# Rescheduling the last attention tiles, their top-k rounds, exp and gathers across the expert groups

A Trainium2 kernel in raw Bass, reviewed for correctness before it was run.

## The reference

~~~python
import numpy as np
import jax
import jax.numpy as jnp
def _softmax(x, axis=-1):
    return jax.nn.softmax(x, axis=axis)
def _gelu(x):
    return jax.nn.gelu(x, approximate=True)
def _silu(x):
    return jax.nn.silu(x)
def _sigmoid(x):
    return jax.nn.sigmoid(x)
def _layernorm(x, axis=-1, eps=1e-05):
    m = jnp.mean(x, axis=axis, keepdims=True)
    v = jnp.var(x, axis=axis, keepdims=True)
    return (x - m) / jnp.sqrt(v + eps)
def _scatter_add(tgt, idx, src, axis=0):
    return tgt.at[idx].add(src)
def _segment_sum(src, seg, n):
    return jax.ops.segment_sum(src, seg, n)
kernel_name = 'mk_prb_d1_jaxref_r8_b5fa3d'
def setup_inputs(seed: int=0):
    np.random.seed(seed)
    _w = jnp.asarray
    def _L0_attn_setup():
        import jax, jax.numpy as jnp
        import numpy as np
        import math
        D = 256
        K = 64
        NUM_HEADS = 32
        HEAD_DIM = K // NUM_HEADS
        SPARSITY = 0.1
        LN_EPS = 1e-05
        key = jax.random.key(seed)
        ks = jax.random.split(key, 12)
        B, S = (1, 128)
        sc = 0.02
        inp = {'x': jax.random.normal(ks[0], (B, S, D), dtype=jnp.float32), 'gamma': jnp.ones((D,), jnp.float32), 'beta': jnp.zeros((D,), jnp.float32), 'W1': jax.random.normal(ks[1], (128, D), jnp.float32) * sc, 'b1': jnp.zeros((128,), jnp.float32), 'W2': jax.random.normal(ks[2], (64, 128), jnp.float32) * sc, 'b2': jnp.zeros((64,), jnp.float32), 'W3': jax.random.normal(ks[3], (1, 64), jnp.float32) * sc, 'b3': jnp.zeros((1,), jnp.float32), 'Wqkv': jax.random.normal(ks[4], (3 * K, D), jnp.float32) * sc, 'bqkv': jnp.zeros((3 * K,), jnp.float32), 'Wout': jax.random.normal(ks[5], (D, K), jnp.float32) * sc, 'bout': jnp.zeros((D,), jnp.float32)}
        return inp
    _L0_attn_in = _L0_attn_setup()
    def _L0_ffn_setup():
        import jax, jax.numpy as jnp
        import numpy as np
        B, S, D = (4, 512, 256)
        E, K, I, J = (8, 2, 176, 704)
        CAP_FACTOR = 1.25
        STD = 0.02
        def _moe_routed(x_flat, router, w_up_gate, w_down):
            T, d = x_flat.shape
            logits = jnp.einsum('td,de->te', x_flat, router)
            topk_logits, sel = jax.lax.top_k(logits, K)
            cw = jax.nn.softmax(topk_logits, axis=-1).astype(x_flat.dtype)
            C = int(np.ceil(T * K / E * CAP_FACTOR))
            e_flat = sel.reshape(-1)
            oh = jax.nn.one_hot(e_flat, E, dtype=jnp.int32)
            pos_all = jnp.cumsum(oh, axis=0) - oh
            pos = jnp.take_along_axis(pos_all, e_flat[:, None], axis=1)[:, 0]
            valid = pos < C
            safe_pos = jnp.where(valid, pos, C)
            tok = jnp.repeat(jnp.arange(T), K)
            buf = jnp.zeros((E, C, d), x_flat.dtype).at[e_flat, safe_pos].set(x_flat[tok], mode='drop')
            gate_up = jnp.einsum('ecd,edm->ecm', buf, w_up_gate)
            gate, up = jnp.split(gate_up, [I], axis=-1)
            h = jax.nn.silu(gate) * up
            out_buf = jnp.einsum('eci,eid->ecd', h, w_down)
            gathered = out_buf[e_flat, jnp.minimum(safe_pos, C - 1)]
            gathered = gathered * valid[:, None].astype(x_flat.dtype)
            w = cw.reshape(-1)
            y = jnp.zeros((T, d), x_flat.dtype).at[tok].add(w[:, None] * gathered)
            return y
        def _shared_mlp(x_flat, shared_w_up_gate, shared_w_down):
            gu = jnp.einsum('td,dm->tm', x_flat, shared_w_up_gate)
            gate, up = jnp.split(gu, [J], axis=-1)
            return jnp.einsum('tm,md->td', jax.nn.silu(gate) * up, shared_w_down)
        key = jax.random.key(seed)
        kx, kr, ku, kd, ksu, ksd = jax.random.split(key, 6)
        x = jax.random.normal(kx, (B, S, D), dtype=jnp.float32)
        router = STD * jax.random.truncated_normal(kr, -3, 3, (D, E), dtype=jnp.float32)
        w_up_gate = STD * jax.random.truncated_normal(ku, -3, 3, (E, D, 2 * I), dtype=jnp.float32)
        w_down = STD * jax.random.truncated_normal(kd, -3, 3, (E, I, D), dtype=jnp.float32)
        shared_w_up_gate = STD * jax.random.truncated_normal(ksu, -3, 3, (D, 2 * J), dtype=jnp.float32)
        shared_w_down = STD * jax.random.truncated_normal(ksd, -3, 3, (J, D), dtype=jnp.float32)
        return {'x': x, 'router': router, 'w_up_gate': w_up_gate, 'w_down': w_down, 'shared_w_up_gate': shared_w_up_gate, 'shared_w_down': shared_w_down}
    _L0_ffn_in = _L0_ffn_setup()
    _d = {'L0_attn_x': _L0_attn_in['x'], 'L0_attn_gamma': _L0_attn_in['gamma'], 'L0_attn_beta': _L0_attn_in['beta'], 'L0_attn_W1': _L0_attn_in['W1'], 'L0_attn_b1': _L0_attn_in['b1'], 'L0_attn_W2': _L0_attn_in['W2'], 'L0_attn_b2': _L0_attn_in['b2'], 'L0_attn_W3': _L0_attn_in['W3'], 'L0_attn_b3': _L0_attn_in['b3'], 'L0_attn_Wqkv': _L0_attn_in['Wqkv'], 'L0_attn_bqkv': _L0_attn_in['bqkv'], 'L0_attn_Wout': _L0_attn_in['Wout'], 'L0_attn_bout': _L0_attn_in['bout'], 'L0_ffn_router': _L0_ffn_in['router'], 'L0_ffn_w_up_gate': _L0_ffn_in['w_up_gate'], 'L0_ffn_w_down': _L0_ffn_in['w_down'], 'L0_ffn_shared_w_up_gate': _L0_ffn_in['shared_w_up_gate'], 'L0_ffn_shared_w_down': _L0_ffn_in['shared_w_down']}
    _x0 = _d['L0_attn_x']
    _d['L0_attn_x'] = jax.random.normal(jax.random.fold_in(jax.random.key(seed), 1), (16, 256, 256), dtype=_x0.dtype)
    del _x0
    return _d
def reference(L0_attn_x, L0_attn_gamma, L0_attn_beta, L0_attn_W1, L0_attn_b1, L0_attn_W2, L0_attn_b2, L0_attn_W3, L0_attn_b3, L0_attn_Wqkv, L0_attn_bqkv, L0_attn_Wout, L0_attn_bout, L0_ffn_router, L0_ffn_w_up_gate, L0_ffn_w_down, L0_ffn_shared_w_up_gate, L0_ffn_shared_w_down):
    def _L0_attn_ref(x, gamma, beta, W1, b1, W2, b2, W3, b3, Wqkv, bqkv, Wout, bout):
        import jax, jax.numpy as jnp
        import numpy as np
        import math
        D = 256
        K = 64
        NUM_HEADS = 32
        HEAD_DIM = K // NUM_HEADS
        SPARSITY = 0.1
        LN_EPS = 1e-05
        B, S, d = x.shape
        mu = jnp.mean(x, -1, keepdims=True)
        var = jnp.var(x, -1, keepdims=True)
        xn = (x - mu) * jax.lax.rsqrt(var + LN_EPS) * gamma + beta
        h = jnp.einsum('bsd,fd->bsf', xn, W1)
        pair = jax.nn.relu(h[:, :, None, :] - h[:, None, :, :] + b1)
        pair = jax.nn.relu(jnp.einsum('bijf,gf->bijg', pair, W2) + b2)
        sim = jnp.einsum('bijg,og->bijo', pair, W3)[..., 0] + b3[0]
        diag = jnp.arange(S)
        sim = sim.at[:, diag, diag].set(0.0)
        k_sparse = max(1, int(S * SPARSITY))
        _, top_idx = jax.lax.top_k(sim, k_sparse)
        mask = jnp.full((B, S, S), -jnp.inf, dtype=x.dtype)
        bidx = jnp.arange(B)[:, None, None]
        iidx = jnp.arange(S)[None, :, None]
        mask = mask.at[bidx, iidx, top_idx].set(0.0)
        qkv = jnp.einsum('bsd,ed->bse', xn, Wqkv) + bqkv
        q, k, v = jnp.split(qkv, 3, axis=-1)
        def heads(t):
            return t.reshape(B, S, NUM_HEADS, HEAD_DIM).transpose(0, 2, 1, 3)
        q, k, v = (heads(q), heads(k), heads(v))
        scores = jnp.einsum('bhid,bhjd->bhij', q, k) / math.sqrt(HEAD_DIM)
        scores = scores + mask[:, None, :, :]
        attn = jax.nn.softmax(scores, axis=-1)
        ao = jnp.einsum('bhij,bhjd->bhid', attn, v)
        ao = ao.transpose(0, 2, 1, 3).reshape(B, S, K)
        out = jnp.einsum('bsk,dk->bsd', ao, Wout) + bout
        return x + out
    def _L0_ffn_ref(x, router, w_up_gate, w_down, shared_w_up_gate, shared_w_down):
        import jax, jax.numpy as jnp
        import numpy as np
        B, S, D = (4, 512, 256)
        E, K, I, J = (8, 2, 176, 704)
        CAP_FACTOR = 1.25
        STD = 0.02
        def _moe_routed(x_flat, router, w_up_gate, w_down):
            T, d = x_flat.shape
            logits = jnp.einsum('td,de->te', x_flat, router)
            topk_logits, sel = jax.lax.top_k(logits, K)
            cw = jax.nn.softmax(topk_logits, axis=-1).astype(x_flat.dtype)
            C = int(np.ceil(T * K / E * CAP_FACTOR))
            e_flat = sel.reshape(-1)
            oh = jax.nn.one_hot(e_flat, E, dtype=jnp.int32)
            pos_all = jnp.cumsum(oh, axis=0) - oh
            pos = jnp.take_along_axis(pos_all, e_flat[:, None], axis=1)[:, 0]
            valid = pos < C
            safe_pos = jnp.where(valid, pos, C)
            tok = jnp.repeat(jnp.arange(T), K)
            buf = jnp.zeros((E, C, d), x_flat.dtype).at[e_flat, safe_pos].set(x_flat[tok], mode='drop')
            gate_up = jnp.einsum('ecd,edm->ecm', buf, w_up_gate)
            gate, up = jnp.split(gate_up, [I], axis=-1)
            h = jax.nn.silu(gate) * up
            out_buf = jnp.einsum('eci,eid->ecd', h, w_down)
            gathered = out_buf[e_flat, jnp.minimum(safe_pos, C - 1)]
            gathered = gathered * valid[:, None].astype(x_flat.dtype)
            w = cw.reshape(-1)
            y = jnp.zeros((T, d), x_flat.dtype).at[tok].add(w[:, None] * gathered)
            return y
        def _shared_mlp(x_flat, shared_w_up_gate, shared_w_down):
            gu = jnp.einsum('td,dm->tm', x_flat, shared_w_up_gate)
            gate, up = jnp.split(gu, [J], axis=-1)
            return jnp.einsum('tm,md->td', jax.nn.silu(gate) * up, shared_w_down)
        b, s, d = x.shape
        x_flat = x.reshape(b * s, d)
        routed = _moe_routed(x_flat, router, w_up_gate, w_down)
        shared = _shared_mlp(x_flat, shared_w_up_gate, shared_w_down)
        return (routed + shared).reshape(b, s, d)
    x = L0_attn_x
    xn = _layernorm(x, axis=-1)
    x = x + _L0_attn_ref(xn, L0_attn_gamma, L0_attn_beta, L0_attn_W1, L0_attn_b1, L0_attn_W2, L0_attn_b2, L0_attn_W3, L0_attn_b3, L0_attn_Wqkv, L0_attn_bqkv, L0_attn_Wout, L0_attn_bout) + _L0_ffn_ref(xn, L0_ffn_router, L0_ffn_w_up_gate, L0_ffn_w_down, L0_ffn_shared_w_up_gate, L0_ffn_shared_w_down)
    return x
_drawn_inputs = setup_inputs
def setup_inputs(seed=0):
    import zlib
    import numpy as np
    out = dict(_drawn_inputs(seed))
    spreads = {'L0_attn_gamma': (1.0, 0.6),
     'L0_attn_beta': (0.0, 0.8),
     'L0_attn_b1': (0.0, 0.8),
     'L0_attn_b2': (0.0, 0.8),
     'L0_attn_bqkv': (0.0, 0.8),
     'L0_attn_bout': (0.0, 0.734)}
    factors = {'L0_attn_W1': 8.0,
     'L0_attn_W2': 8.0,
     'L0_attn_W3': 8.0,
     'L0_attn_Wqkv': 8.0,
     'L0_attn_Wout': 5.594,
     'L0_ffn_router': 8.0,
     'L0_ffn_w_up_gate': 8.0,
     'L0_ffn_w_down': 8.0,
     'L0_ffn_shared_w_up_gate': 4.22,
     'L0_ffn_shared_w_down': 4.214}
    for name, (base, spread) in spreads.items():
        noise = np.random.default_rng([zlib.crc32(name.encode()), seed]).standard_normal(out[name].shape)
        drawn = base * np.exp(spread * noise) if base else spread * noise
        out[name] = jnp.asarray(drawn.astype(out[name].dtype))
    for name, factor in factors.items():
        out[name] = (out[name] * factor).astype(out[name].dtype)
    return out
~~~

## The kernel before

This version passed the check below.

Parts that the change does not touch are left out, as marked.

~~~python
import concourse.bass as bass
from concourse import mybir
from contextlib import ExitStack
def lsn_attention_moe_block(
    nc: bass.Bass,
    x_d: bass.AP,
    gamma_d: bass.AP,
    beta_d: bass.AP,
    w1t_d: bass.AP,
    b1_d: bass.AP,
    w2t_d: bass.AP,
    b2_d: bass.AP,
    w3_d: bass.AP,
    b3_d: bass.AP,
    wqkvt_d: bass.AP,
    bqkv_d: bass.AP,
    woutt_d: bass.AP,
    bout_d: bass.AP,
    router_d: bass.AP,
    wug_d: bass.AP,
    wdn_d: bass.AP,
    swug_d: bass.AP,
    swdn_d: bass.AP,
    out_d: bass.AP,
):
# ... lines 26 to 28 left out
    ALU = mybir.AluOpType
    ACT = mybir.ActivationFunctionType
    AX = mybir.AxisListType.X
    ds = bass.ds
    P = 128
    NB, S, D = x_d.shape
    DC = D // P
    NT = NB * S // P
    HALVES = S // P
    F1, G2 = w2t_d.shape
    KD = woutt_d.shape[0]
    HEADS, HD = 32, KD // 32
    TOPK = max(1, int(S * 0.1))
    ROUNDS = (TOPK + 7) // 8
    EPS = 1e-5
    SCALE = float(HD) ** -0.5
    E = router_d.shape[1]
    TOKENS = NB * S
    CAP = -(-TOKENS * 2 * 5 // (E * 4))
    SLOTS = E * CAP
    I = wdn_d.shape[1]
    TAIL = 64
    IM = I - TAIL
    J = swdn_d.shape[0]
    JC = (J - TAIL) // P
    LOWEST = -3.0e38
    UNIT = 4
    STEP_ROWS = 2 * UNIT
    STEPS = P // STEP_ROWS
    BSTEPS = HALVES * STEPS
# ... lines 59 to 61 left out
    NPE = CAP // P
    GPE = NPE // 2
    GB = 2 * GPE
    CT = 4
    NCH = NT // CT
    BEHIND = 3
    XE = 4
    RING = 4
    AHEAD = 2
    x_t = x_d.rearrange("b (h p) d -> p (b h) d", p=P)
    out_t = out_d.rearrange("b (h p) d -> p (b h) d", p=P)
    kv_dram = nc.dram_tensor("kv_rows", (TOKENS, 2 * KD), f32, kind="Internal").ap()
    slot_dram = nc.dram_tensor("slot_inputs", (SLOTS, D), f32, kind="Internal").ap()
    xn_dram = nc.dram_tensor("xn_rows", (P, TOKENS // P, D), f32, kind="Internal").ap()
    yslot_dram = nc.dram_tensor("slot_outputs", (SLOTS, D), f32, kind="Internal").ap()
    ctx = ExitStack()
    with ctx:
        def sb(name, shape, dt=f32):
            return ctx.enter_context(nc.sbuf_tensor(name, shape, dt))
        def sem(name):
            return ctx.enter_context(nc.semaphore(name))
# ... lines 83 to 101 left out
        ARENA = 39584
# ... lines 103 to 129 left out
        attn_base = taken[0]
        kvg = part(2 * TOPK * 2 * KD, 2, TOPK)
        prod_at = taken[0]
        prod = part(TOPK * KD, TOPK)
        taken[0] = prod_at
        pve = part(TOPK * (KD + HEADS), TOPK)
        sc = part(TOPK * HEADS, TOPK)
        z1 = part(S)
        z_both = part(HALVES * S, HALVES)
# ... lines 139 to 142 left out
        KEPT = ARENA - NT * D
# ... lines 144 to 171 left out
        bqkv = part(3 * KD)
        assert taken[0] <= attn_base + TOPK * 2 * KD
        taken[0] = attn_base + TOPK * 2 * KD
        logits = part(NT * E, NT)
        best = part(NT * E, NT)
# ... lines 177 to 190 left out
        valid = part(NT * 2, NT)
        assert taken[0] <= attn_base + 2 * TOPK * 2 * KD
        taken[0] = 0
        xe = [part(2 * D, 2) for _ in range(XE)]
# ... lines 195 to 225 left out
        ps = ctx.enter_context(nc.psum_tensor("ps", [P, 8, 512], f32))
# ... lines 227 to 285 left out
        idx_ready = sem("idx_ready")
        gathered = [sem(f"gathered{h}") for h in range(HALVES)]
        attn_step = sem("attn_step")
        exp_ready = sem("exp_ready")
        xe_loaded = [sem(f"xe_loaded{i}") for i in range(XE)]
        wug_loaded = [sem(f"wug_loaded{i}") for i in range(2)]
        wdn_loaded = [sem(f"wdn_loaded{i}") for i in range(2)]
        xn_spilled = sem("xn_spilled")
        we_high = [sem(f"we_high{i}") for i in range(2)]
        we_low = [sem(f"we_low{i}") for i in range(2)]
        xt_done = sem("xt_done")
        xt_high = sem("xt_high")
        xt_low = sem("xt_low")
        gu_done = sem("gu_done")
        silu_done = sem("silu_done")
        mul_done = sem("mul_done")
        h_high = sem("h_high")
        h_low = sem("h_low")
        down_done = sem("down_done")
        down_copied = sem("down_copied")
        y_stored = [sem(f"y_stored{i}") for i in range(2)]
        pads_zeroed = sem("pads_zeroed")
        swug_loaded = sem("swug_loaded")
        swdn_loaded = sem("swdn_loaded")
        sgu_done = sem("sgu_done")
        ssilu_done = sem("ssilu_done")
        smul_done = sem("smul_done")
        shigh_done = sem("shigh_done")
        slow_done = sem("slow_done")
        shared_high = sem("shared_high")
        shared_split = sem("shared_split")
        xT_high = sem("xT_high")
        xT_low = sem("xT_low")
        aoT_high = sem("aoT_high")
        aoT_low = sem("aoT_low")
        aoT_done = sem("aoT_done")
        sdown_done = sem("sdown_done")
        ys_gathered = [[sem(f"ys_gathered{i}{half}") for half in ("front", "back")] for i in range(2)]
        resid_loaded = sem("resid_loaded")
        resid_ready = sem("resid_ready")
        prep_step = sem("prep_step")
        out_ready = sem("out_ready")
        down_taken = sem("down_taken")
        out_stored = [sem(f"out_stored{i}") for i in range(2)]
        START = 1
        started = [*ln_step, logits_ready, logits_saved, t1_ready, t2_ready, xT1s_ready, xn2T_ready, h_saved, qkv_ready, qkv_saved, kv_stored,
                   xT1_kept]
        FIRST_CONSTS, LATE_CONSTS = 16 * (5 + 2 * DC), 16 * 7
        LN = [3 * HALVES + 2, 3 * HALVES + 1]
        TS = 3 * ROUNDS - 1
        FOLDS = (12, 6, 3, 2, 1)
        SUBBED, PV_DONE = 4, 5
        AS = PV_DONE + len(FOLDS) + 2
        MADE = 11 + HALVES
        LAG = 3
        GATHER_AT = 9
        PREP = 2 * CT
        SM = JC + 1
        SLOTS_S = NCH * SM
        GROUPS = BSTEPS // 2
        COPY, MOVE = 17, 20
        def dve_rows(s):
            return (6, 7, 6, 3, 3, 7, 5, 4, 5, 2, 7, 6, 2, 2, 3, 6)[s % STEPS]
        passed = {name: sem(f"{name}_passed") for name in ("dve", "pe", "pool")}
        def wait_alone(eng, name, what, value):
            eng.wait_ge(what, value)
            eng.sem_inc(passed[name], 1)
        UG_HIGH = {GPE * e - 3: e for e in range(1, E)}
        UG_LOW = {GPE * e - 2: e for e in range(1, E)}
        DN_HIGH = {GPE * e: e for e in range(1, E)}
        DN_LOW = {GPE * e + 1: e for e in range(1, E)}
        ALL = GB * (E // 2)
        EXP_AT = 0
        SWUG_HIGH, SWUG_LOW = {29: 0, 31: 1}, {32: 0, 34: 1}
        SWDN_HIGH, SWDN_LOW = 34, 37
        EXP_GROUP = {5: NT - 4, 23: NT - 3}
        TOKENS_HIGH, TOKENS_LOW = 36, 38
        EXP_SLOT = {10: NT - 2, 33: NT - 1}
        def expert_gate_up(i):
            return [(wug[i], *(h[:, :, :] for h in wug_r[i]))]
        def expert_down(i):
            return [(wdn[i][rows, m, :], *(h[rows, m, :] for h in wdn_r[i])) for m, rows in enumerate((slice(0, IM), slice(TAIL, 2 * TAIL)))]
        def expert_activations(g):
            return [(rows, sge[g % 3][rows, m, :], *(h[rows, m, :] for h in hTe_r[g % BEHIND]))
                    for m, rows in enumerate((slice(0, IM), slice(TAIL, 2 * TAIL)))]
        def slot_rows(m):
            return slice(0, P) if m < JC else slice(KD, KD + TAIL)
        def ps_heads():
            return ps[0:KD, 3, :]
        def ps_out(n, tiles=1):
            return ps[:, 4 + n:4 + n + tiles, 0:D]
        block = ctx.enter_context(nc.Block())
        @block.sync
        def _(sp):
            def load_x(b):
                sp.dma_start(xn1[:, ds(b * HALVES, HALVES), :], x_t[:, ds(b * HALVES, HALVES), :]).then_inc(x_loaded, 16)
            def load_const(dst, src, done):
                sp.dma_start(dst, src).then_inc(done, 16)
            load_x(0)
            for s in started:
                sp.sem_inc(s, START)
            load_const(router[:, :, :], router_d.rearrange("(c p) f -> p c f", p=P), first_loaded)
            load_const(w1t[:, :, :], w1t_d.rearrange("(c p) f -> p c f", p=P), first_loaded)
            for c in range(DC):
                load_const(gamma[:, c:c + 1], gamma_d[c * P:(c + 1) * P].rearrange("(p o) -> p o", o=1), first_loaded)
            for c in range(DC):
                load_const(beta[:, c:c + 1], beta_d[c * P:(c + 1) * P].rearrange("(p o) -> p o", o=1), first_loaded)
            sp.wait_ge(x_loaded, 16)
            load_x(1)
            load_const(wqkvt[:, :, :], wqkvt_d.rearrange("(c p) f -> p c f", p=P), first_loaded)
            load_const(b1[:, :], b1_d.rearrange("(p o) -> p o", o=1), first_loaded)
            load_const(bqkv[:, :], bqkv_d.partition_broadcast(P), first_loaded)
            load_const(w2t[:, :], w2t_d, late_loaded)
            sp.wait_ge(x_loaded, 32)
            load_x(2)
            load_const(b2[0:G2, :], b2_d.rearrange("(p o) -> p o", o=1), late_loaded)
            load_const(b2[G2:2 * G2, :], b2_d.rearrange("(p o) -> p o", o=1), late_loaded)
            load_const(b3[:, :], b3_d.partition_broadcast(P), late_loaded)
            load_const(bout[:, :], bout_d.partition_broadcast(P), late_loaded)
            sp.wait_ge(made, 1)
            load_const(w3win[0:G2, 32:33], w3_d.rearrange("o g -> g o"), late_loaded)
            load_const(w3win[G2:2 * G2, 33:34], w3_d.rearrange("o g -> g o"), late_loaded)
            LOADS = 4
            sp.wait_ge(x_loaded, 48)
            load_x(3)
            sp.wait_ge(made, 2)
            zv = slot_dram.rearrange("(k p n) d -> p k (n d)", k=NB, p=P)
            def store_batch(b):
                sp.dma_start(zv[:, ds(b, 1), :].rearrange("p k n -> p (k n)"), zeros).then_inc(slots_zeroed, 16)
                sp.wait_ge(ln_step[0], START + (b + 1) * LN[0])
                sp.dma_start(xn_dram[:, ds(b * HALVES, HALVES), :], xn1[:, ds(b * HALVES, HALVES), :]).then_inc(xn_spilled, 16)
                sp.wait_ge(qkv_saved, START + b * 2 + 2)
                sp.dma_start(kv_dram[ds(b * S, S), :].rearrange("(h p) n -> p h n", p=P), kvs)\
                  .then_inc(kv_stored, 16)
            with sp.Fori(0, NB - LOADS) as b:
                sp.wait_ge(x_loaded, b * 16 + 16 * LOADS)
                load_x(b + LOADS)
                store_batch(b)
            with sp.Fori(NB - LOADS, NB) as b:
                store_batch(b)
            sp.wait_ge(route_done, 1)
            sp.wait_ge(xn_spilled, 16 * NB)
            def stage(b):
                sp.dma_start(xstage[:, :, :], xn_dram[:, ds(b * HALVES, HALVES), :]).then_inc(staged, 16)
                sp.dma_start(istage[:, :], slot_put[:, ds(b * (HALVES * 2), HALVES * 2)]).then_inc(staged, 16)
            stage(0)
            with sp.Fori(1, NB) as b:
                sp.wait_ge(scattered, b * (16 * 2 * HALVES))
                stage(b)
            sp.wait_ge(batch_copied, NB)
            def expert_rows(dram, g):
# ... lines 437 to 456 left out
            SPLIT = 4
            SWUG_LOAD = 5
            SWDN_LOAD = SWUG_LOAD + 2 * DC * SPLIT
            WIDTH = 2 * J // SPLIT
# ... lines 461 to 510 left out
        def _(pool):
# ... lines 512 to 543 left out
            def scatter_batch(b, before=None):
                wait_alone(pool, "pool", staged, b * 32 + 32)
                for h in range(HALVES):
                    for k in range(2):
                        if before is not None:
                            pace(before, TOPK + 2 * h + k)
                        pool.indirect_dma_start(
                            out=slot_dram, out_offset=bass.IndirectOffsetOnAxis(ap=istage[:, 2 * h + k:2 * h + k + 1], axis=0),
                            in_=xstage[:, h, :], in_offset=None, bounds_check=SLOTS - 1, oob_is_err=False).then_inc(scattered, 16)
            held = {}
            def hold(what, count):
                if count > held.get(what.name, 0):
                    held[what.name] = count
                    wait_alone(pool, "pool", what, count)
            def gather_turn(t, r):
                if t == NT - 4:
                    return l2_done, NB * BSTEPS - BSTEPS + GATHER_AT + r * (BSTEPS - GATHER_AT) // TOPK
                if t == NT - 1 and r >= IN_GROUPS:
                    return sgu_done, 1 + (r - IN_GROUPS) // 2
                return gu_done, GATHER_GROUP[t] + r * 5 // 8
            def gather_tile(b, h, first, paced, rows=range(TOPK)):
                t = b * HALVES + h
                wait_alone(pool, "pool", idx_ready, t + 1)
                if not first:
                    wait_alone(pool, "pool", attn_step, (t - 2) * AS + PV_DONE)
                for r in rows:
                    if r and r < paced:
                        pace(b, h * (ROW - TOPK) + r)
                    if r >= paced and t >= NT - 4:
                        hold(*gather_turn(t, r))
                    pool.indirect_dma_start(
                        out=kvg[:, h, r, :], out_offset=None, in_=kv_dram,
                        in_offset=bass.IndirectOffsetOnAxis(ap=gidx[:, h, r:r + 1], axis=0)).then_inc(gathered[h], 16)
            def split_expert(parts, loaded, count, done):
                pool.wait_ge(loaded, count)
                for i, (raw, high, low) in enumerate(parts):
                    nc.gpsimd.tensor_copy(high, raw).then_inc(we_high[0], 1)
                    wait_alone(pool, "pool", we_high[0], done + (i + 1))
                    nc.gpsimd.tensor_tensor(low, raw, high.bitcast(f32), ALU.subtract).then_inc(we_low[0], 1)
                    wait_alone(pool, "pool", we_low[0], done + (i + 1))
            def zero_pads():
                pool.wait_ge(l2_done, NB * BSTEPS)
                for high, low in (*wdn_r, *hTe_r):
                    nc.gpsimd.memset(high[0:TAIL, 1, :].bitcast(f32), 0.0).then_inc(pads_zeroed, 1)
                    nc.gpsimd.memset(low[0:TAIL, 1, :].bitcast(f32), 0.0).then_inc(pads_zeroed, 1)
            def add_residual(c):
                pool.wait_ge(resid_loaded, (c + 1) * 32)
                if c >= 2:
                    pool.wait_ge(out_stored[c % 2], c // 2 * 32)
                nc.gpsimd.tensor_tensor(fin[c % 2], resid, xnb, ALU.add).then_inc(resid_ready, 1)
                pool.wait_ge(resid_ready, 2 * c + 1)
                nc.gpsimd.tensor_tensor(fin[c % 2], fin[c % 2], bout[:, :].unsqueeze(1).to_broadcast([P, CT, D]), ALU.add)\
                    .then_inc(resid_ready, 1)
            GATHER_GROUP = {NT - 3: 0, NT - 2: 16, NT - 1: 32}
            IN_GROUPS = 13
            EARLY = 5
            EVERY = 1
            ROW = HALVES * TOPK + 4
            for b in range(EARLY):
                scatter_batch(b)
            for h in range(HALVES):
                gather_tile(0, h, True, TOPK)
            with pool.Fori(1, NB - EARLY + 1) as b:
                gather_tile(b, 0, False, TOPK)
                scatter_batch(b + (EARLY - 1), b)
                gather_tile(b, 1, False, TOPK)
            with pool.Fori(NB - EARLY + 1, NB - 2) as b:
                for h in range(HALVES):
                    gather_tile(b, h, False, TOPK)
            gather_tile(NB - 2, 0, False, 0)
            wait_alone(pool, "pool", gathered[0], (NB - 1) * (16 * TOPK))
            split_expert(expert_gate_up(0), wug_loaded[0], 16, 0)
            split_expert(expert_down(0), wdn_loaded[0], 32, 1)
            zero_pads()
            gather_tile(NB - 2, 1, False, 0)
            gather_tile(NB - 1, 0, False, 0)
            gather_tile(NB - 1, 1, False, 0, range(IN_GROUPS + 7))
            add_residual(0)
            gather_tile(NB - 1, 1, False, 0, range(IN_GROUPS + 7, TOPK))
            def output_turn(c, i):
                if c == 0:
                    return 4 + i * 3 // 4
                return (10, 15, 20, 25, 30, 36, 42)[c - 1] + i * 5 // 8
            def gather_outputs(c):
                if c == 0:
                    pool.wait_ge(down_done, ALL)
                    pool.wait_ge(y_stored[0], 16 * ALL // 2)
                    pool.wait_ge(y_stored[1], 16 * ALL // 2)
                if c >= 2:
                    pool.wait_ge(prep_step, (c - 1) * PREP)
                for n in range(CT):
                    for k in range(2):
                        hold(sgu_done, output_turn(c, 2 * n + k))
                        pool.indirect_dma_start(
                            out=ys[c % 2][:, n, k, :], out_offset=None, in_=yslot_dram,
                            in_offset=bass.IndirectOffsetOnAxis(ap=slot_get[:, c * CT + n, k:k + 1], axis=0))\
                            .then_inc(ys_gathered[c % 2][n // 2], 16)
            for c in range(NCH):
                if c:
                    add_residual(c)
                gather_outputs(c)
        @block.tensor
        def _(pe):
            pe.wait_ge(made, MADE)
            def transpose_first(b):
                pe.wait_ge(ln_step[0], START + b * LN[0] + (LN[0] - 1))
                pe.wait_ge(xT1_kept, START + b)
                for h in range(HALVES):
                    for c in range(DC):
                        last = nc.tensor.transpose(ps_t1[:, c, h * P:(h + 1) * P], xn1s[:, h, c * P:(c + 1) * P], ident[:, :])
                last.then_inc(t1_ready, 1)
            def router_logits(b):
                pe.wait_ge(xT1s_ready, START + b + 1)
                pe.wait_ge(logits_saved, START + b)
                for h in range(HALVES):
                    for c in range(DC):
                        last = nc.tensor.matmul(ps_logit[:, h, :], xT1s[:, c, h * P:(h + 1) * P], router[:, c, :],
                                                start=(c == 0), stop=(c == DC - 1))
                last.then_inc(logits_ready, 1)
            def transpose_second(b):
                pe.wait_ge(ln_step[1], START + b * LN[1] + LN[1])
                pe.wait_ge(xn2T_ready, START + b * DC)
                for h in range(HALVES):
                    for c in range(DC):
                        last = nc.tensor.transpose(ps_t2[:, c, h * P:(h + 1) * P], xn2s[:, h, c * P:(c + 1) * P], ident[:, :])
                last.then_inc(t2_ready, 1)
            def project(b):
                pe.wait_ge(xn2T_ready, START + b * DC + DC)
                pe.wait_ge(h_saved, START + b * 2)
                for c in range(DC):
                    last = nc.tensor.matmul(ps_h, w1t[:, c, :], xn2T[:, c, :], start=(c == 0), stop=(c == DC - 1))
                last.then_inc(h_ready, 1)
                pe.wait_ge(qkv_saved, START + b * 2)
                for h in range(HALVES):
                    for c in range(DC):
                        last = nc.tensor.matmul(ps_qkv[:, h, 0:3 * KD], xn2T[:, c, h * P:(h + 1) * P], wqkvt[:, c, :],
                                                start=(c == 0), stop=(c == DC - 1))
                last.then_inc(qkv_ready, 1)
            transpose_first(0)
            pe.wait_ge(first_loaded, FIRST_CONSTS)
            router_logits(0)
            with pe.Fori(0, NB - 1) as b:
                transpose_first(b + 1)
                transpose_second(b)
                router_logits(b + 1)
                project(b)
            transpose_second(NB - 1)
            project(NB - 1)
            pe.wait_ge(h_saved, START + 2 * NB)
            pe.wait_ge(qkv_saved, START + 2 * NB)
            pe.wait_ge(late_loaded, LATE_CONSTS)
            def count_choices():
                pe.wait_ge(hot_ready, 1)
                hv = hots.rearrange("p t e -> p (t e)")
# ... lines 698 to 832 left out
        def _(act):
# ... lines 834 to 951 left out
            for g in range(ALL):
# ... lines 953 to 965 left out
                if g == SWDN_HIGH:
                    shared_down_high()
                if g in EXP_GROUP:
                    exp_scores(EXP_GROUP[g])
                if g == TOKENS_HIGH:
                    tokens_high(0)
# ... lines 972 to 1004 left out
        def _(dve):
# ... lines 1006 to 1062 left out
            ROUTED = NT // 4
# ... lines 1064 to 1141 left out
            def topk_rows(t, h, b):
                dve.wait_ge(topk_step, t * TS + TS)
                nc.vector.tensor_scalar(gidx[:, h, :], idx8[:, :, :].rearrange("p r k -> p (r k)"), batch_row[:, ds(b, 1)], None, ALU.add)\
                    .then_inc(idx_ready, 1)
            def weigh(t, h, n, first=False):
                if not first:
                    dve.wait_ge(attn_step, t * AS)
                dve.wait_ge(gathered[h], n * (16 * TOPK))
                nc.vector.tensor_tensor(prod, kvg[:, h, :, 0:KD], qao[:, ds(t, 1), :].to_broadcast([P, TOPK, KD]), ALU.mult)\
                    .then_inc(attn_step, 1)
            def add_pairs(t):
# ... lines 1153 to 1159 left out
            def less_max(t):
                dve.wait_ge(attn_step, t * AS + 3)
                nc.vector.tensor_tensor(sc, sc, smax[:, :].unsqueeze(1).to_broadcast([P, TOPK, HEADS]), ALU.subtract)\
                    .then_inc(attn_step, 1)
            def times_values(t, h):
                dve.wait_ge(exp_ready, t + 1)
                nc.vector.tensor_tensor(pve[:, :, 0:KD].rearrange("p r (h d) -> p r h d", d=2),
                                        kvg[:, h, :, KD:2 * KD].rearrange("p r (h d) -> p r h d", d=2),
                                        pve[:, :, KD:KD + HEADS].unsqueeze(3).to_broadcast([P, TOPK, HEADS, 2]), ALU.mult)\
                    .then_inc(attn_step, 1)
            def fold(t, i):
                n = FOLDS[i]
                rows = TOPK - sum(FOLDS[:i])
                dve.wait_ge(attn_step, t * AS + (PV_DONE + i))
                nc.vector.tensor_tensor(pve[:, 0:n, :], pve[:, 0:n, :], pve[:, rows - n:rows, :], ALU.add).then_inc(attn_step, 1)
# ... lines 1175 to 1182 left out
            TAKE, TOP = 5, 6
# ... lines 1184 to 1197 left out
                    for k in range(dve_rows(s)):
                        relu1_row(b, i, s, k)
                        if k == 0:
                            if s == COPY and done < 3:
                                copy_batch(b + 1, 1 - i)
                            if topk and s == TAKE:
                                take_sims(found_b)
                            if topk and 0 <= r < ROUNDS:
                                topk_max(found, h, r, found_b)
                            if topk and r == ROUNDS:
                                topk_rows(found, h, found_b)
                            if late and s16 == 3:
                                times_values(summed, h)
                            if late and s16 == 4:
                                fold(summed, 0)
                            if late and s16 == 10:
                                fold(summed, 1)
                            if late and s16 == 11:
                                fold(summed, 3)
                            if early and s16 == 13:
                                add_pairs(scored)
                            if early and s16 == 14:
                                find_max(scored)
                            if early and s16 == 15:
                                less_max(scored)
                        if k == 1:
                            if early and s16 == 12:
                                weigh(scored, scored_h, scored_n, done == 1)
                        if k == min(2, dve_rows(s) - 1):
                            if topk and 0 <= r < ROUNDS:
                                topk_find(found, h, r)
                            if late and s16 == 10:
                                fold(summed, 2)
                            if late and s16 == 11:
                                fold(summed, 4)
                        if k == min(3, dve_rows(s) - 1):
                            if late and s16 == 11:
                                invert(summed)
                        if k == min(4, dve_rows(s) - 1):
                            if late and s16 == 11:
                                scale(summed)
            pair_batch(0, 0, 0)
            pair_batch(1, 1, 1)
            for b in range(2, NB - 1):
                pair_batch(b, b % 2, 2)
            pair_batch(NB - 1, 1, 3)
            def split_low(parts, high_done, done, low_done):
                for i, (raw, high, low) in enumerate(parts):
                    dve.wait_ge(high_done, done + (i + 1))
                    nc.vector.tensor_tensor(low, raw, high.bitcast(f32), ALU.subtract).then_inc(low_done, 1)
            def tokens_low(c):
                dve.wait_ge(xT_high, c + 1)
                high, low = xT_r[c % 2]
                nc.vector.tensor_tensor(low[:, :, :], xT1[:, :, c * (CT * P):(c + 1) * (CT * P)], high[:, :, :].bitcast(f32), ALU.subtract)\
                    .then_inc(xT_low, 1)
            def slots_low(g):
                dve.wait_ge(xt_high, g + 1)
                x = xTe_r[g % (AHEAD + 1)]
                nc.vector.tensor_tensor(x[1][:, :, :], ps_xt(g), x[0][:, :, :].bitcast(f32), ALU.subtract).then_inc(xt_low, 1)
            def gate_times_up(g):
                dve.wait_ge(silu_done, g + 1)
                for (rows, h, high, low), up in zip(expert_activations(g), (ps_up(g), ps_tail(g)[TAIL:2 * TAIL])):
                    last = nc.vector.tensor_tensor(h, h, up, ALU.mult)
                last.then_inc(mul_done, 1)
            def activations_low(g):
                dve.wait_ge(h_high, g + 1)
                for rows, h, high, low in expert_activations(g):
                    last = nc.vector.tensor_tensor(low, h, high.bitcast(f32), ALU.subtract)
                last.then_inc(h_low, 1)
            def last_topk(t, *rounds):
                for r in rounds:
                    topk_max(t, t % 2, r, NB - 1)
                    topk_find(t, t % 2, r)
                    if r == ROUNDS - 1:
                        topk_rows(t, t % 2, NB - 1)
            TOPK_AT = {5: (NT - 2, 0), 12: (NT - 2, 1), 14: (NT - 2, 2), 15: (NT - 2, 3), 22: (NT - 1, 0), 29: (NT - 1, 1), 30: (NT - 1, 2, 3)}
            ATTENTION_AT = {g: (t, i) for t, groups in ((NT - 4, (0, 1, 2, 4, 7, 9, 10, 12)), (NT - 3, (17, 19, 20, 22, 24, 25, 27, 29)))
                            for i, g in enumerate(groups)}
            ATTENTION_SLOT = {q: (t, i) for t, slots in ((NT - 2, (0, 1, 6, 7, 12, 13, 18, 19)), (NT - 1, (24, 25, 30, 31, 36, 37, 42, 43)))
                              for i, q in enumerate(slots)}
            WEIGH_SLOT = {(NCH - 1) * SM + 3: (NCH - 2, (0, 1)), (NCH - 1) * SM + 4: (NCH - 2, (2, 3)), (NCH - 1) * SM + JC: (NCH - 1, (0, 1))}
            for c in range(NCH - 2):
                WEIGH_SLOT[c * SM + SM + 4] = (c, (0, 1))
                WEIGH_SLOT[c * SM + SM + JC] = (c, (2, 3))
            def last_attention(t, i):
                h = t % 2
                if i == 0:
                    weigh(t, h, t // 2 + 1)
                if i == 1:
                    add_pairs(t)
                if i == 2:
                    find_max(t)
                if i == 3:
                    less_max(t)
                if i == 4:
                    times_values(t, h)
                if i == 5:
                    fold(t, 0)
                if i == 6:
                    for f in (1, 2, 3):
                        fold(t, f)
                if i == 7:
                    fold(t, 4)
                    invert(t)
                    scale(t)
            for g in range(AHEAD):
                slots_low(g)
            take_sims(NB - 1)
            for g in range(ALL):
                gate_times_up(g)
                if g:
                    activations_low(g - 1)
                if g + AHEAD < ALL:
                    slots_low(g + AHEAD)
                if g in UG_LOW:
                    e = UG_LOW[g]
                    split_low(expert_gate_up(e % 2), we_high[e % 2], e // 2 * 3, we_low[e % 2])
                if g in DN_LOW:
                    e = DN_LOW[g]
                    split_low(expert_down(e % 2), we_high[e % 2], e // 2 * 3 + 1, we_low[e % 2])
                if g in SWUG_LOW:
                    k = SWUG_LOW[g]
                    split_low([(swug[:, k, :], *(h[:, k, :] for h in swug_r))], shared_high, k, shared_split)
                if g == SWDN_LOW:
                    split_low([(swdn, *(h[:, :, :] for h in swdn_r))], shared_high, DC, shared_split)
                if g in TOPK_AT:
                    last_topk(*TOPK_AT[g])
                if g in ATTENTION_AT:
                    last_attention(*ATTENTION_AT[g])
                if g == TOKENS_LOW:
                    tokens_low(0)
            def slot_times_up(q):
                m = q % SM
                rows, bank = slot_rows(m), 2 * (q % 2) + 1 if m < JC else 2
                dve.wait_ge(ssilu_done, q + 1)
                nc.vector.tensor_tensor(sgs[q % 2][rows], sgs[q % 2][rows], ps[rows, bank, :], ALU.mult).then_inc(smul_done, 1)
            def slot_low(q):
                rows = slot_rows(q % SM)
                high, low = hTs_r[q % RING]
                dve.wait_ge(shigh_done, q + 1)
                nc.vector.tensor_tensor(low[rows, :], sgs[q % 2][rows], high[rows, :].bitcast(f32), ALU.subtract).then_inc(slow_done, 1)
            def heads_low(c):
                high, low = hTs_r[(c * SM + JC) % RING]
                dve.wait_ge(aoT_high, c + 1)
                nc.vector.tensor_tensor(low[0:KD, :], ps_heads(), high[0:KD, :].bitcast(f32), ALU.subtract).then_inc(aoT_low, 1)
            def weigh_output(c, n):
                if n == 0 and c == NCH - 1:
                    dve.wait_ge(resid_ready, 2 * c + 2)
                if n % 2 == 0:
                    dve.wait_ge(ys_gathered[c % 2][n // 2], (c // 2 + 1) * (16 * CT))
                    if c < NCH - 1:
                        dve.wait_ge(down_taken, 2 * c + (n // 2 + 1))
# ... lines 1350 to 1385 left out
_PRE = "L0_attn_"
_INS = [("L0_attn_x", False), ("L0_attn_gamma", False), ("L0_attn_beta", False), ("L0_attn_W1", True), ("L0_attn_b1", False),
        ("L0_attn_W2", True), ("L0_attn_b2", False), ("L0_attn_W3", False), ("L0_attn_b3", False), ("L0_attn_Wqkv", True),
        ("L0_attn_bqkv", False), ("L0_attn_Wout", True), ("L0_attn_bout", False), ("L0_ffn_router", False),
        ("L0_ffn_w_up_gate", False), ("L0_ffn_w_down", False), ("L0_ffn_shared_w_up_gate", False),
        ("L0_ffn_shared_w_down", False)]
_OUTS = [((16, 256, 256), "float32")]
def kernel(**inputs):
# ... lines 1394 to 1396 left out
    from concourse.bass_utils import run_bass_kernel_spmd as _run
    nc = _bacc.Bacc("TRN2", target_bir_lowering=False, num_devices=1)
    arrays, args = {}, []
    for name, transposed in _INS:
# ... lines 1401 to 1409 left out
        args.append(nc.dram_tensor(f"in_{name}_dram", a.shape, _mybir.dt.from_np(a.dtype), kind="ExternalInput").ap())
    for i, (shape, dtype) in enumerate(_OUTS):
        dt = _mybir.dt.from_np(_np.dtype(dtype))
        args.append(nc.dram_tensor(f"out_{i}_dram", shape, dt, kind="ExternalOutput").ap())
# ... lines 1414 to 1418 left out
~~~

## The change

The change re-spaces the VectorE work for the last attention tiles among the 40 expert groups, so that attention and top-k pieces fall into groups with spare time. The exp of tile NT-3 on ScalarE moves two groups later, to follow its new score steps. The first two top-k rounds of tile NT-1 move earlier. GpSimd adds the first residual chunk as soon as the gathers paced by the expert groups are issued, rather than after part of the gathers paced by the shared MLP.

~~~diff
--- before.py
+++ after.py
@@ -357,9 +357,9 @@
         ALL = GB * (E // 2)
         EXP_AT = 0
         SWUG_HIGH, SWUG_LOW = {29: 0, 31: 1}, {32: 0, 34: 1}
         SWDN_HIGH, SWDN_LOW = 34, 37
-        EXP_GROUP = {5: NT - 4, 23: NT - 3}
+        EXP_GROUP = {5: NT - 4, 25: NT - 3}
         TOKENS_HIGH, TOKENS_LOW = 36, 38
         EXP_SLOT = {10: NT - 2, 33: NT - 1}
         def expert_gate_up(i):
             return [(wug[i], *(h[:, :, :] for h in wug_r[i]))]
@@ -616,11 +616,11 @@
             split_expert(expert_down(0), wdn_loaded[0], 32, 1)
             zero_pads()
             gather_tile(NB - 2, 1, False, 0)
             gather_tile(NB - 1, 0, False, 0)
-            gather_tile(NB - 1, 1, False, 0, range(IN_GROUPS + 7))
+            gather_tile(NB - 1, 1, False, 0, range(IN_GROUPS))
             add_residual(0)
-            gather_tile(NB - 1, 1, False, 0, range(IN_GROUPS + 7, TOPK))
+            gather_tile(NB - 1, 1, False, 0, range(IN_GROUPS, TOPK))
             def output_turn(c, i):
                 if c == 0:
                     return 4 + i * 3 // 4
                 return (10, 15, 20, 25, 30, 36, 42)[c - 1] + i * 5 // 8
@@ -1269,10 +1269,10 @@
                     topk_max(t, t % 2, r, NB - 1)
                     topk_find(t, t % 2, r)
                     if r == ROUNDS - 1:
                         topk_rows(t, t % 2, NB - 1)
-            TOPK_AT = {5: (NT - 2, 0), 12: (NT - 2, 1), 14: (NT - 2, 2), 15: (NT - 2, 3), 22: (NT - 1, 0), 29: (NT - 1, 1), 30: (NT - 1, 2, 3)}
-            ATTENTION_AT = {g: (t, i) for t, groups in ((NT - 4, (0, 1, 2, 4, 7, 9, 10, 12)), (NT - 3, (17, 19, 20, 22, 24, 25, 27, 29)))
+            TOPK_AT = {5: (NT - 2, 0), 12: (NT - 2, 1), 14: (NT - 2, 2), 15: (NT - 2, 3), 17: (NT - 1, 0), 25: (NT - 1, 1), 30: (NT - 1, 2, 3)}
+            ATTENTION_AT = {g: (t, i) for t, groups in ((NT - 4, (0, 1, 2, 4, 9, 10, 12, 14)), (NT - 3, (19, 20, 22, 24, 27, 29, 35, 35)))
                             for i, g in enumerate(groups)}
             ATTENTION_SLOT = {q: (t, i) for t, slots in ((NT - 2, (0, 1, 6, 7, 12, 13, 18, 19)), (NT - 1, (24, 25, 30, 31, 36, 37, 42, 43)))
                               for i, q in enumerate(slots)}
             WEIGH_SLOT = {(NCH - 1) * SM + 3: (NCH - 2, (0, 1)), (NCH - 1) * SM + 4: (NCH - 2, (2, 3)), (NCH - 1) * SM + JC: (NCH - 1, (0, 1))}
~~~

## The check

The check is the build for the chip, then a run in the instruction-level simulator with its race detector on. The run must end, and the outputs must be finite and agree with the reference within bounds. The ways it can end:

A. it passes
B. a data race: two accesses to the same memory (SBUF, PSUM or DRAM) that nothing orders, a PSUM bank conflict among them
C. a semaphore race: a wait that different increments can meet, or an increment or clear that is not ordered with a wait and can change what the wait sees
D. deadlock or hang: instructions wait on each other for ever, whether the build finds the cycle, the simulator stops, or the run times out
E. NaN or inf turns up in an output or on the way
F. wrong values: finite, but they differ from the reference by more than the check allows
G. a read of memory that was never written or still holds another tile's data, or an access out of bounds
H. the build refuses the kernel: no space, an operand or instruction that the hardware rules do not allow, or a check of the builder such as low-precision accumulation
I. the chip stops the program with an error

## The review, before the run

Sizes: NT = 32, TOPK = 25, ALL = 40, AS = 12, PV_DONE = 5, FOLDS has five entries. The tiles concerned are 28 (NT-4) to 31 (NT-1).

**VectorE schedule and `attn_step` (least trusted).** Each tile raises `attn_step` by 12: weigh 1, add_pairs 2, find_max 3, less_max 4, times_values 5, five folds to 10, invert 11, scale 12. The visible waits match this (`t * AS + 3` in less_max, `t * AS + (PV_DONE + i)` in fold). Every one of these steps is a VectorE operation.

The schedule is the dict comprehension `{g: (t, i) for t, groups in (...) for i, g in enumerate(groups)}`, keyed by group. The new list for NT-3 is `(19, 20, 22, 24, 27, 29, 35, 35)`. Key 35 is produced twice, first as (29, 6) and then as (29, 7). A dict keeps only the last, so `ATTENTION_AT[35]` is (29, 7) and step 6 vanishes. The loop calls `last_attention(*ATTENTION_AT[g])` once per group, and nothing else emits step 6.

Step 6 is `for f in (1, 2, 3): fold(t, f)`. After step 5 at g = 29, the counter is 29·12 + 6 = 354. At g = 35, step 7 starts with `fold(t, 4)`, which waits for 29·12 + 9 = 357. The three missing increments belonged to the dropped folds. Any later increment sits behind this wait on the same in-order VectorE queue, so the wait can never be met.

The other lists have distinct keys. NT-4 has 0, 1, 2, 4, 9, 10, 12, 14, and none coincides with an NT-3 key. In the old table 17…29 were all distinct too, so each step was emitted.

**What stalls behind it.** VectorE has issued `slots_low(37)` when it blocks; `slots_low(38)` belongs to g = 36. The gate-up of group 38 lacks its low half, so `gu_done` should stop at 38 or below. The tile 31 gather with r = 12 holds for 32 + 60//8 = 39, so GpSimd stops there. ScalarE and TensorE then run out of inputs. The run cannot end.

**`add_residual(0)` moved earlier.** It now follows gather r = 12 (`gu_done` 39) instead of r = 19 (`sgu_done` 4). Whether `fin[0]` overlaps live expert storage cannot be settled from the lines shown. It is not reached before the stall, so a race there could not come first.

**Exp for NT-3.** less_max is at g = 24, `EXP_GROUP` puts exp at 25 and times_values is at 27. The order is SUBBED, exp, `exp_ready`, as before, with no cycle against `silu_done`. Safe.

**NT-4.** less_max at 4, exp at 5, times_values at 9, scale at 14. weigh of tile 29 at 19 waits for 29·12 = 348, which g = 14 supplies. Safe.

**Gathers against `kvg` reuse.** Tile 30 waits for `attn_step` 28·12 + 5, met at g = 9. Tile 31 waits for 29·12 + 5, met at g = 27. The `idx_ready` counts of 31 and 32 come at g = 15 and g = 30, unchanged. Tile 29's last gather holds `gu_done` 15 and its weigh is at 19. Safe.

**Split of the tile 31 gather.** `range(13)` and `range(13, 25)` cover 25 rows, so the `gathered[1]` total is unchanged. Repeating the two opening waits is harmless.

**Top-k for NT-1.** Rounds 0, 1 and 2–3 are now at 17, 25 and 30. They still follow tile 30's last round at 15 and keep their order on one engine. `gidx[:, 1, :]` is rewritten at 30, after tile 29's gathers. Safe.

**Shapes, numerics, build rules.** No operand, shape or dtype changes. Losing folds would give wrong sums if execution could pass them, but the semaphore wait blocks first.

Chances: A 2%, B 2%, C 1%, D 92%, E 0.5%, F 1.5%, G 0.5%, H 0.5%, I 0%.

Forecast: D

## The result

The version deadlocked.

~~~text
DeadlockException: Deadlock detected!
simulate(): machine quiescent with 19 timeline(s) still parked — deadlock:
  core 0 I-14614: parked on SemWait { wait: SyncWait { sync_type: semaphore, id: 161, ant_name: Some("mul_done"), wait_mode: sem_ge_imm, wait_value: Some(37), wait_reg: None }, receive_overhead_ns: 8 }
  core 0 I-14615: parked on DeviceAcquire { device: Engine { engine: Activation, component: WAIT_STAGE }, role: OTHER, parts: DeviceParts { mask: 65535, mode: 0 } }
  core 0 I-14617: parked on DeviceAcquire { device: Engine { engine: Activation, component: WAIT_STAGE }, role: OTHER, parts: DeviceParts { mask: 65535, mode: 0 } }
  core 0 I-20211: parked on SemWait { wait: SyncWait { sync_type: semaphore, id: 141, ant_name: Some("attn_step"), wait_mode: sem_ge_imm, wait_value: Some(357), wait_reg: None }, receive_overhead_ns: 7 }
  core 0 I-20213: parked on DeviceAcquire { device: Engine { engine: DVE, component: WAIT_STAGE }, role: OTHER, parts: DeviceParts { mask: 65535, mode: 0 } }
  core 0 I-20215: parked on DeviceAcquire { device: Engine { engine: DVE, component: WAIT_STAGE }, role: OTHER, parts: DeviceParts { mask: 65535, mode: 0 } }
  core 0 I-20217: parked on DeviceAcquire { device: Engine { engine: DVE, component: WAIT_STAGE }, role: OTHER, parts: DeviceParts { mask: 65535, mode: 0 } }
  core 0 I-20218: parked on DeviceAcquire { device: Engine { engine: DVE, component: WAIT_STAGE }, role: OTHER, parts: DeviceParts { mask: 65535, mode: 0 } }
  core 0 I-20220: parked on DeviceAcquire { device: Engine { engine: DVE, component: WAIT_STAGE }, role: OTHER, parts: DeviceParts { mask: 65535, mode: 0 } }
  core 0 I-20221: parked on DeviceAcquire { device: Engine { engine: DVE, component: WAIT_STAGE }, role: OTHER, parts: DeviceParts { mask: 65535, mode: 0 } }
  core 0 I-20223: parked on DeviceAcquire { device: Engine { engine: DVE, component: WAIT_STAGE }, role: OTHER, parts: DeviceParts { mask: 65535, mode: 0 } }
  core 0 I-20225: parked on DeviceAcquire { device: Engine { engine: DVE, component: WAIT_STAGE }, role: OTHER, parts: DeviceParts { mask: 65535, mode: 0 } }
  core 0 I-20232: parked on DeviceAcquire { device: Engine { engine: DVE, component: ISSUE_QUEUE }, role: OTHER, parts: DeviceParts { mask: 65535, mode: 0 } }
  core 0 I-2040: parked on SemWait { wait: SyncWait { sync_type: semaphore, id: 159, ant_name: Some("gu_done"), wait_mode: sem_ge_imm, wait_value: Some(39), wait_reg: None }, receive_overhead_ns: 8 }
  core 0 I-459: parked on SemWait { wait: SyncWait { s
~~~

## The repair

A later version passed the same check. Against the failing version:

~~~diff
--- before.py
+++ after.py
@@ -582,18 +582,20 @@
                     nc.gpsimd.tensor_tensor(low, raw, high.bitcast(f32), ALU.subtract).then_inc(we_low[0], 1)
                     wait_alone(pool, "pool", we_low[0], done + (i + 1))
             def zero_pads():
                 pool.wait_ge(l2_done, NB * BSTEPS)
                 for high, low in (*wdn_r, *hTe_r):
                     nc.gpsimd.memset(high[0:TAIL, 1, :].bitcast(f32), 0.0).then_inc(pads_zeroed, 1)
                     nc.gpsimd.memset(low[0:TAIL, 1, :].bitcast(f32), 0.0).then_inc(pads_zeroed, 1)
             def add_residual(c):
                 pool.wait_ge(resid_loaded, (c + 1) * 32)
+                if c == 0:
+                    pool.wait_ge(down_done, ALL)
                 if c >= 2:
                     pool.wait_ge(out_stored[c % 2], c // 2 * 32)
                 nc.gpsimd.tensor_tensor(fin[c % 2], resid, xnb, ALU.add).then_inc(resid_ready, 1)
                 pool.wait_ge(resid_ready, 2 * c + 1)
                 nc.gpsimd.tensor_tensor(fin[c % 2], fin[c % 2], bout[:, :].unsqueeze(1).to_broadcast([P, CT, D]), ALU.add)\
                     .then_inc(resid_ready, 1)
             GATHER_GROUP = {NT - 3: 0, NT - 2: 16, NT - 1: 32}
             IN_GROUPS = 13
             EARLY = 5
@@ -611,21 +613,21 @@
                 for h in range(HALVES):
                     gather_tile(b, h, False, TOPK)
             gather_tile(NB - 2, 0, False, 0)
             wait_alone(pool, "pool", gathered[0], (NB - 1) * (16 * TOPK))
             split_expert(expert_gate_up(0), wug_loaded[0], 16, 0)
             split_expert(expert_down(0), wdn_loaded[0], 32, 1)
             zero_pads()
             gather_tile(NB - 2, 1, False, 0)
             gather_tile(NB - 1, 0, False, 0)
-            gather_tile(NB - 1, 1, False, 0, range(IN_GROUPS))
+            gather_tile(NB - 1, 1, False, 0, range(IN_GROUPS + 4))
             add_residual(0)
-            gather_tile(NB - 1, 1, False, 0, range(IN_GROUPS, TOPK))
+            gather_tile(NB - 1, 1, False, 0, range(IN_GROUPS + 4, TOPK))
             def output_turn(c, i):
                 if c == 0:
                     return 4 + i * 3 // 4
                 return (10, 15, 20, 25, 30, 36, 42)[c - 1] + i * 5 // 8
             def gather_outputs(c):
                 if c == 0:
                     pool.wait_ge(down_done, ALL)
                     pool.wait_ge(y_stored[0], 16 * ALL // 2)
                     pool.wait_ge(y_stored[1], 16 * ALL // 2)
@@ -1265,19 +1267,19 @@
                     last = nc.vector.tensor_tensor(low, h, high.bitcast(f32), ALU.subtract)
                 last.then_inc(h_low, 1)
             def last_topk(t, *rounds):
                 for r in rounds:
                     topk_max(t, t % 2, r, NB - 1)
                     topk_find(t, t % 2, r)
                     if r == ROUNDS - 1:
                         topk_rows(t, t % 2, NB - 1)
             TOPK_AT = {5: (NT - 2, 0), 12: (NT - 2, 1), 14: (NT - 2, 2), 15: (NT - 2, 3), 17: (NT - 1, 0), 25: (NT - 1, 1), 30: (NT - 1, 2, 3)}
-            ATTENTION_AT = {g: (t, i) for t, groups in ((NT - 4, (0, 1, 2, 4, 9, 10, 12, 14)), (NT - 3, (19, 20, 22, 24, 27, 29, 35, 35)))
+            ATTENTION_AT = {g: (t, i) for t, groups in ((NT - 4, (0, 1, 2, 4, 9, 10, 12, 14)), (NT - 3, (19, 20, 22, 24, 27, 29, 35, 39)))
                             for i, g in enumerate(groups)}
             ATTENTION_SLOT = {q: (t, i) for t, slots in ((NT - 2, (0, 1, 6, 7, 12, 13, 18, 19)), (NT - 1, (24, 25, 30, 31, 36, 37, 42, 43)))
                               for i, q in enumerate(slots)}
             WEIGH_SLOT = {(NCH - 1) * SM + 3: (NCH - 2, (0, 1)), (NCH - 1) * SM + 4: (NCH - 2, (2, 3)), (NCH - 1) * SM + JC: (NCH - 1, (0, 1))}
             for c in range(NCH - 2):
                 WEIGH_SLOT[c * SM + SM + 4] = (c, (0, 1))
                 WEIGH_SLOT[c * SM + SM + JC] = (c, (2, 3))
             def last_attention(t, i):
                 h = t % 2
~~~

## Which parts matter

Each of these was run through the same check:

- only the part of the repair at lines 591 to 591 (from `if c >= 2:`) of the failing version: deadlocked, as before
- only the part of the repair at lines 620 to 622 (from `gather_tile(NB - 1, 1, False, 0, range(IN_GROUPS))`) of the failing version: deadlocked, as before
- only the part of the repair at lines 1274 to 1274 (from `ATTENTION_AT = {g: (t, i) for t, groups in ((NT - 4, (0, 1, 2, 4, 9, 1`) of the failing version: failed with a data race ("RaceCondition: Single-core race (core 0) / WRITE(arena) without proper synchronization with prior op READ(hTe1_high_65) which is DVE instruction #3724, but this WRITE is only synchronized with DVE instructions through #3722. / Prior Instruction I-20243 : DVE TensorTensor out=[dt.float32r@hTe1_low_66_set+33024:[[512, 64], [1, 256]]] in=[dt.float32@arena_set+2544128:[[39584, 64], [1, 256]], dt.float32@hTe1_high_65_set+33024:[[512, 64], [1, 256]]] op=AluOpType.subtract  update:S[h_low]++1")
- the repair without its part at lines 591 to 591 (from `if c >= 2:`) of the failing version: failed with a data race ("RaceCondition: Single-core race (core 0) / WRITE(arena) without proper synchronization with prior op READ(hTe2_high_67) which is DVE instruction #3728, but this WRITE is only synchronized with DVE instructions through #3727. / Prior Instruction I-20250 : DVE TensorTensor wait:S[h_high]>=39 out=[dt.float32r@hTe2_low_68_set:[[512, 112], [1, 256]]] in=[dt.float32@xstage_set:[[512, 112], [1, 256]], dt.float32@hTe2_high_67_set:[[512, 112], [1, 256]]] op=AluOpType.subtract ")
- the repair without its part at lines 620 to 622 (from `gather_tile(NB - 1, 1, False, 0, range(IN_GROUPS))`) of the failing version: passed the check
- the repair without its part at lines 1274 to 1274 (from `ATTENTION_AT = {g: (t, i) for t, groups in ((NT - 4, (0, 1, 2, 4, 9, 1`) of the failing version: deadlocked, as before

## Why

**The fault.** The new table entry for tile NT-3 is `(NT - 3, (19, 20, 22, 24, 27, 29, 35, 35))`. The comprehension `{g: (t, i) for t, groups in (...) for i, g in enumerate(groups)}` uses the group as dict key. Key 35 is produced as (29, 6), then as (29, 7), and the second replaces the first. The group loop makes one call, `last_attention(*ATTENTION_AT[g])`, so step 6 of tile 29 is never emitted: `for f in (1, 2, 3): fold(t, f)`.

**The arithmetic.** NT = 32 and AS = 5 + 5 + 2 = 12, so tile 29 starts with `attn_step` at 348. Five single steps (weigh, add_pairs, find_max, less_max, times_values) and `fold(t, 0)` bring it to 354. Step 7 opens with `fold(t, 4)`, which waits for 348 + 5 + 4 = 357. That is I-20211, parked on `attn_step` >= 357.

**Order on the engines.** On VectorE, trip g = 35 issues `gate_times_up(35)`, `activations_low(34)` and `slots_low(37)`, then `fold(29, 4)`. The three folds that should raise the counter are nowhere in the stream. Every later VectorE increment of `attn_step` stands behind this waiter on the same in-order queue.

`gate_times_up(36)` and `slots_low(38)` belong to trip 36, after the waiter in code order. The first would raise `mul_done` to 37, which ScalarE awaits in I-14614. The second would supply the low half of group 38.

I-2040 awaits `gu_done` >= 39. This equals the hold for tile 31, r = 12: `GATHER_GROUP[t] + r * 5 // 8` = 32 + 7. TensorE's lines are left out and the message is cut off, so the link from `xt_low` to `gu_done` is inferred.

**A second fault, hidden by the first.** With only the table repaired, a run fails with a data race: a write to the arena against a VectorE read of `hTe1_high`. The change had moved `add_residual(0)` from after gather r = 19, which holds `sgu_done` 4, to after r = 12, which holds `gu_done` 39. The full repair less the new wait has it after r = 16, which holds `sgu_done` 2. That also races, against the read that waits for `h_high` >= 39, which is the first operation of `activations_low(38)`.

The write is most likely that of `fin[0]`. The writing instruction is not printed and the allocation of `fin` is left out, but the wait that removes the race sits in front of that write.

**The repair.**
- Line 1274 sets the last group to 39. All eight keys are distinct again, step 6 runs at 35 and step 7 at 39. This cures the deadlock; without it the repair still deadlocks.
- `pool.wait_ge(down_done, ALL)` for c == 0 removes the race. The wait is a real semaphore ordering; that it follows the VectorE reads by way of TensorE's down matmuls is inferred, since those lines are left out. Without it the repair races.
- The gather split at `IN_GROUPS + 4` is not needed: the repair without it passed. It changes only where in the gather order the residual is added.

The smallest change shown to pass is therefore line 1274 with the new wait. Another unused key for step 7, above 35 and below 40, would also restore step 6 ahead of step 7; not run. Keeping the earlier split at `IN_GROUPS + 7` in place of the new wait is also not run on this schedule.

## On a chip

The hang would happen on a chip too: the three increments are absent from the instruction stream, and VectorE's queue is in order, so the wait for 357 can never be met. The Trainium skill's "Debugging Trainium Hangs" page names unsatisfiable semaphore waits as a cause of kernel hangs, and its page "PSUM — Partial Sum Buffer" gives VectorE's queue as strict FIFO; the rest follows from the code.

## The review in hindsight

The review was right, and its reasoning matches the tool's values. The deciding step was to read the table as a dict: "Key 35 is produced twice, first as (29, 6) and then as (29, 7). A dict keeps only the last". It then counted `attn_step` to 354 against a wait of 357, the number in the message. It also placed the tile 31 gather at `gu_done` 39, as the tool printed.

It rightly declined to call the earlier `add_residual(0)` safe: "Whether `fin[0]` overlaps live expert storage cannot be settled from the lines shown." The run with only the table repaired showed a race of that kind, and the review's point that it could not come first before the stall also held. No real flaw is visible in the lines it could check.

## What to carry to other kernels

When a schedule is a dict built from hand-written slot lists, check that every key is unique across all the lists: a repeated key silently drops a step, and with it the semaphore increments that later waits count on. Count the steps emitted per tile against the per-tile total used in the waits. When work that writes shared storage is moved earlier, find the wait that ordered it after the last reader, since a pacing wait may have been doing that job. After a deadlock is explained, look for what lay behind it: here a race appeared as soon as the hang was gone.
